# A change to a kernel

A Trainium2 kernel in raw Bass. Each change is traced through the code before it is run; then its result is given, and at the end why.

## The inputs

From the reference program:

~~~python
kernel_name = 'mk_gnn_preln_d2_gnn_r8_6b074a'
~~~

The reference program's inputs, by name, type and shape:

~~~text
x: float32 [1250, 512]
src: int32 [21250]
dst: int32 [21250]
edge_attr_128: float32 [21250, 128]
L0_gnn_Wl0: float32 [512, 512]
L0_gnn_bl0: float32 [512]
L0_gnn_Wr0: float32 [512, 512]
L0_gnn_Wl1: float32 [512, 512]
L0_gnn_bl1: float32 [512]
L0_gnn_Wr1: float32 [512, 512]
L1_gnn_W1: float32 [512, 640]
L1_gnn_b1: float32 [512]
L1_gnn_W2: float32 [512, 512]
L1_gnn_b2: float32 [512]
L1_gnn_W_ih: float32 [1536, 512]
L1_gnn_W_hh: float32 [1536, 512]
L1_gnn_b_ih: float32 [1536]
L1_gnn_b_hh: float32 [1536]
L1_gnn_gamma: float32 [512]
L1_gnn_beta: float32 [512]
L1_gnn_run_mean: float32 [512]
L1_gnn_run_var: float32 [512]
~~~

## The kernel

This version passes the check below. Parts that the changes do not touch are left out, as marked.

~~~python
import concourse.bass as bass
from concourse import mybir
from contextlib import ExitStack
P = 128
N = 1250
D = 512
ED = 128
E = 21250
NT = -(-N // P)
NP = NT * P
LAST = N - (NT - 1) * P
KC = D // P
ET = -(-E // P)
FULL = E // P
TAIL = E - FULL * P
U = 3
TC = 172
ROWS2 = ET - P
# ... lines 19 to 27 stand in the diff
    if _n:
        JOBS.append(("g", _n - 1))
# ... lines 30 to 41 left out
JOB = {name: i for i, name in enumerate(JOBS)}
# ... lines 43 to 47 left out
def build_gnn(nc, x, src, dst, edge_attr, Wl0, bl0, Wr0, Wl1, bl1, Wr1, W1, b1, W2, b2, W_ih, W_hh,
              b_ih, b_hh, gamma, beta, run_mean, run_var, out, p_table, h_stash, xh_stash):
    f32, f32r, f16, i32 = mybir.dt.float32, mybir.dt.float32r, mybir.dt.float16, mybir.dt.int32
    ALU, ACT, AX = mybir.AluOpType, mybir.ActivationFunctionType, mybir.AxisListType
    weight_rows = {"Wl0": Wl0, "Wr0": Wr0, "Wl1": Wl1, "Wr1": Wr1, "W1a": W1, "W2": W2}
    for g, gate in enumerate("rzn"):
        weight_rows["ih_" + gate] = W_ih[g * D:(g + 1) * D, :]
        weight_rows["hh_" + gate] = W_hh[g * D:(g + 1) * D, :]
    with ExitStack() as ctx:
        KB = 1024
# ... lines 58 to 63 left out
        class Part:
            def __init__(self, start, nbytes):
                self.at, self.end = start, start + nbytes
            def __call__(self, name, shape, dt):
                size = mybir.dt.size(dt)
                for s in shape[1:]:
                    size *= s
                size += (-size) % 32
                t = nc.alloc_sbuf_tensor_at(name, shape, dt, offset=self.at)
                self.at += size
                assert self.at <= self.end, (name, self.at - self.end)
                return t
        def part(nbytes):
            return Part(region(nbytes), nbytes)
        misc = part(13 * KB + KB // 4)
        ident = misc("ident", [P, P], f32)
        cntb = Part(misc.at, 5 * KB)("cntb", [P, NP], f32)
        iota = misc("iota", [P, NP], f32)
        srcI = misc("srcI", [P, TC], i32)
        dstF = misc("dstF", [P, TC], f32)
        tab = misc("tab", [1, 32], i32)
        ea_row = misc("ea_row", [1, TC], i32)
        cnt = misc("cnt", [P, NT], f32)
        rcnt = misc("rcnt", [P, NT], f32)
        bn6 = misc("bn6", [P, NT, 6], f32)
        mv = misc("mv", [P, NT, 2], f32)
        ln = misc("ln", [P, 6, NT], f32)
        rstd = misc("rstd", [P, NT], f32)
        shift = misc("shift", [P, NT], f32)
        w1b_at = misc.at
        W1b_hi = misc("W1b_hi", [P, D], f32r)
        W1b_lo = misc("W1b_lo", [P, D], f32r)
        W1b_done = Part(w1b_at, 4 * KB)
# ... lines 97 to 106 stand in the diff
        slot["E"] = (W1b_hi, W1b_lo)
# ... lines 108 to 122 stand in the diff
        src_i = rows("src_i", [P, 2, P], i32)
        real_i = rows("real_i", [P, P], i32)
# ... lines 125 to 135 left out
        line = rows("line", [1, 8, 32], f32)
# ... lines 137 to 139 left out
        RT_lo = late("RT_lo", [P, KC, NP], f32r)
        late_at = late.at
# ... lines 142 to 151 stand in the diff
        h2 = before("h2", [P, NT, D], f32)
        gru = Part(late_at, 30 * KB)
        slot["C"] = (gru("slotC_hi", [P, KC, D], f32r), gru("slotC_lo", [P, KC, D], f32r))
        ta = [gru(f"ta{j}", [P, D], f32) for j in range(2)]
        tb = [gru(f"tb{j}", [P, D], f32) for j in range(2)]
        tc = [gru(f"tc{j}", [P, D], f32) for j in range(2)]
# ... lines 158 to 163 stand in the diff
        ht = [tmps(f"ht{j}", [P, D], f32) for j in range(2)]
        va = [tmps(f"va{j}", [P, D], f32) for j in range(2)]
        za = [tmps(f"za{j}", [P, D], f32) for j in range(2)]
# ... lines 167 to 169 left out
        tf = [gates(f"tf{j}", [P, D], f32) for j in range(2)]
        bias = part(10 * KB)
# ... lines 172 to 175 left out
        G_b = bias("G_b", [P, D], f32)
        B_b = bias("B_b", [P, D], f32)
# ... lines 178 to 180 left out
        psA = [ctx.enter_context(nc.psum_tensor(f"psA{q}", [P, 3 * D], f32)) for q in range(2)]
        psT = [ctx.enter_context(nc.psum_tensor(f"psT{q}", [P, D], f32)) for q in range(2)]
        bank = [psA[b // 3][:, (b % 3) * D:(b % 3 + 1) * D] for b in range(6)]
        names = """idx_zero idx_loaded x_loaded const rows_f ends_made tables ends_bcast tile_tables
# ... lines 185 to 195 stand in the diff
        h_loaded = [ctx.enter_context(nc.semaphore(f"s_h_loaded{j}")) for j in range(2)]
        xh_loaded = [ctx.enter_context(nc.semaphore(f"s_xh_loaded{j}")) for j in range(2)]
        out_stored = [ctx.enter_context(nc.semaphore(f"s_out_stored{j}")) for j in range(2)]
        block = ctx.enter_context(nc.Block())
        def chunk_visits(eng, c):
            base = eng.value_load(tab[0:1, c:c + 1], min_val=-U * 700, max_val=ET)
            v0 = eng.value_load(tab[0:1, 16 + c:17 + c], min_val=1, max_val=700)
            v1 = eng.value_load(tab[0:1, 17 + c:18 + c], min_val=2, max_val=700)
            return base, v0, v1
        def first_tile(eng, v, base):
            return nc.s_assert_within(eng.snap(v * U + base), 0, TC - U,
                                      skip_runtime_bounds_check_because="the tile tables bound the visits")
        @block.sync
        def _(sp):
# ... lines 210 to 217 left out
            sp.dma_start(real_i[0:FULL - P, :], dst[P * P:FULL * P].rearrange("(t p) -> t p", p=P))\
              .then_inc(S["idx_loaded"], 16)
            sp.dma_start(real_i[FULL - P:FULL - P + 1, :], dst[E - P:E].unsqueeze(0)).then_inc(S["idx_loaded"], 16)
            def stage_weights(w):
                if STAGED.index(w):
                    sp.wait_ge(S["tr_pe"], LAST_JOB[STAGED[STAGED.index(w) - 1]] + 1)
# ... lines 224 to 230 stand in the diff
            sp.dma_start(b2col[:, :], b2.rearrange("(k p) -> p k", p=P), allow_slow_non_contiguous=True)\
              .then_inc(S["bias_loaded"], 16)
            for w in STAGED[1:5]:
                stage_weights(w)
            stage_weights("W2")
# ... lines 236 to 263 stand in the diff
                sp.sem_inc(S["sp_gate"], 1)
                for j in range(U):
                    sp.dma_start(ea[j][:, :], edge_attr[0:P, :]).then_inc(ea_loaded[j], 16)
# ... lines 267 to 290 left out
        def _(pool):
            chain = [0]
            def link(ins):
                chain[0] += 1
                ins.then_inc(S["pool_chain"], 1)
                pool.wait_ge(S["pool_chain"], chain[0])
# ... lines 297 to 310 left out
            pool.memset(xt[:, NT - 1, :], 0.0).then_inc(S["const"], 1)
            pool.iota(iota16[:, :], pattern=[[1, NP]], base=0, channel_multiplier=0,
                      allow_small_or_imprecise_dtypes=True)
# ... lines 314 to 345 stand in the diff
            for j in range(U):
                pool.wait_ge(S["q_used"], end * U + (j + 1))
                pool.sem_inc(S["gate"], 1)
# ... lines 349 to 356 left out
            for n in range(NT):
                pool.wait_ge(S["n_made"], n + 1)
                pool.wait_ge(h_loaded[n % 2], 16 * (n // 2 + 1))
                if n >= 2:
# ... lines 361 to 374 stand in the diff
            def hi_part(name, k):
# ... lines 376 to 382 stand in the diff
                    o = W1b_hi[:, :]
# ... lines 384 to 393 stand in the diff
                else:
# ... lines 395 to 417 stand in the diff
                act.wait_ge(S["z_made"], n + 1)
                if n >= 2:
                    act.wait_ge(S["tr_pe"], JOB[("g", n - 2)] + 1)
                act.activation(ht[n % 2][:, :], za[n % 2][:, :], ACT.Relu).then_inc(S["g_made"], 1)
                if n:
                    hi_part("g", n - 1)
            hi_part("g", NT - 1)
            for n in range(NT):
# ... lines 426 to 446 stand in the diff
            def hi_of_edges(v):
                act.wait_ge(S["ea_T"], v + 1)
                act.wait_ge(S["q_done"], U * v)
                act.activation(eaT_hi[:, :, :], bank[5][:, 0:U * P].rearrange("p (j e) -> p j e", j=U),
                               ACT.Copy).then_inc(S["ea_hi"], 1)
# ... lines 452 to 459 stand in the diff
            for c in range(NT):
                base, v0, v1 = chunk_visits(act, c)
# ... lines 462 to 464 left out
                act.wait_ge(S["R_done"], c + 1)
# ... lines 466 to 471 stand in the diff
            for n in range(KC):
                hi_part("hh_r", n)
# ... lines 474 to 498 left out
        def _(dve):
            chain = [0]
            def link(ins):
                chain[0] += 1
                ins.then_inc(S["dve_chain"], 1)
                dve.wait_ge(S["dve_chain"], chain[0])
# ... lines 505 to 532 left out
            dve.tensor_copy(srcI[:, :], psT[0][:, 256:256 + TC])
            dve.tensor_copy(srcF[:, :], psT[0][:, 256:256 + TC]).then_inc(S["tile_tables"], 1)
            dve.wait_ge(S["reach_T"], 1)
            dve.tensor_copy(line[0:1, 0, 0:NT], psT[1][0:1, 0:NT])
            link(dve.tensor_copy(line[0:1, 1, 0:NT], psT[1][0:1, 16:16 + NT]))
            link(dve.tensor_tensor(line[0:1, 2, 0:NT], line[0:1, 1, 0:NT], line[0:1, 0, 0:NT], ALU.subtract))
            link(dve.tensor_scalar(line_i[0:1, 0, 0:NT], line[0:1, 2, 0:NT], float(U - 1), 43691.0, ALU.add, ALU.mult))
            link(dve.tensor_scalar(line_i[0:1, 1, 0:NT], line_i[0:1, 0, 0:NT], 17, None, ALU.logical_shift_right))
            link(dve.tensor_copy(line[0:1, 3, 16:16 + NT], line_i[0:1, 1, 0:NT]))
# ... lines 542 to 549 left out
            def ln_finish(k):
                dve.tensor_scalar(ln[:, 0, :], mv[:, :, 1], EPS, None, ALU.add).then_inc(S["ln_stats"], 1)
                dve.wait_ge(S["ln_sqrt"], k + 1)
                link(dve.reciprocal(ln[:, 2, :], ln[:, 1, :]))
                link(dve.tensor_tensor(ln[:, 3, :], ln[:, 2, :], ln[:, 2, :], ALU.mult))
                link(dve.tensor_tensor(ln[:, 4, :], ln[:, 3, :], ln[:, 0, :], ALU.mult))
                link(dve.tensor_scalar(ln[:, 5, :], ln[:, 4, :], -0.5, 1.5, ALU.mult, ALU.add))
# ... lines 557 to 588 stand in the diff
                    hi, lo = W1b_hi[:, :], W1b_lo[:, :]
# ... lines 590 to 596 stand in the diff
            dve.wait_ge(S["tab_ready"], 1)
            dve.wait_ge(S["tile_tables"], 1)
            for c in range(NT):
                base, v0, v1 = chunk_visits(dve, c)
                with dve.Fori(v0, v1) as v:
# ... lines 602 to 619 stand in the diff
                    dve.wait_ge(S["g_made"], n - 1)
                link(dve.tensor_tensor(va[n % 2][:, :], bank[4 + n % 2], (bl0_b, bl1_b)[layer][:, :], ALU.add))
                dve.scalar_tensor_tensor(za[n % 2][:, :], bank[2 + n % 2], rcnt[:, n:n + 1], va[n % 2][:, :],
                                         ALU.mult, ALU.add).then_inc(S["z_made"], 1)
# ... lines 624 to 629 left out
            lo_part("g", NT - 1)
# ... lines 631 to 645 stand in the diff
                lo_part("W2", k)
# ... lines 647 to 658 left out
            def lo_of_edges(v):
                dve.wait_ge(S["ea_hi"], v)
                dve.tensor_tensor(eaT_lo[:, :, :], bank[5][:, 0:U * P].rearrange("p (j e) -> p j e", j=U),
                                  eaT_hi[:, :, :].bitcast(f32), ALU.subtract).then_inc(S["ea_lo"], 1)
            def add_gathered(v):
                for j in range(U):
# ... lines 665 to 675 stand in the diff
            for c in range(NT):
                base, v0, v1 = chunk_visits(dve, c)
                with dve.Fori(v0, v1) as v:
                    t = first_tile(dve, v, base)
                    dve.wait_ge(S["summed"], v * U + U)
                    for j in range(U):
                        last = dve.tensor_scalar(hot[j][:, :], iota[:, c * P:(c + 1) * P],
# ... lines 683 to 688 left out
            lo_part("R", NT - 1)
# ... lines 690 to 699 stand in the diff
                last = dve.tensor_copy(cntb[:, q * D:q * D + w], bank[q][:, 0:w])
            last.then_inc(S["cntb_out"], 1)
# ... lines 702 to 749 left out
            def z_finish(n):
# ... lines 751 to 753 left out
                   .then_inc(S["z_mul"], 1)
# ... lines 755 to 761 stand in the diff
                   .then_inc(S["z_out"], 1)
# ... lines 763 to 771 left out
        def _(pe):
# ... lines 773 to 787 left out
            def job(name, k):
                j = JOB[(name, k)]
                if j >= 2:
                    pe.wait_ge(S["tr_lo"], j - 1)
                if name in STAGED and k == 0:
                    pe.wait_ge(S["staged"], 16 * (STAGED.index(name) + 1))
                for b in range(KC):
                    if name == "h" or name == "g":
                        i = ht[k % 2][:, b * P:(b + 1) * P]
                    elif name == "h2":
                        i = h2[:, k, b * P:(b + 1) * P]
                    elif name == "R":
                        i = Rtmp[k % 2][:, b * P:(b + 1) * P]
                    elif name == "W1b":
                        i = stage[:, b, D:D + ED]
                    else:
                        i = stage[:, b, k * P:(k + 1) * P]
                    last = pe.transpose(psT[j % 2][:, b * P:(b + 1) * P], i, ident[:, :])
                last.then_inc(S["tr_pe"], 1)
            def product(o, lhs, rhs, start=True, stop=True):
                for kc in range(KC):
                    for p, (a, b) in enumerate(((0, 0), (0, 1), (1, 0))):
                        last = pe.matmul(o, lhs[a](kc), rhs[b](kc), start=start and kc == 0 and p == 0,
# ... lines 811 to 817 stand in the diff
            pe.wait_ge(S["tab_ready"], 1)
            pe.wait_ge(S["const"], 2)
# ... lines 820 to 825 stand in the diff
                A = psA[c % 2]
                for q in range(3):
                    pe.matmul(A[:, q * D:(q + 1) * D], zeros16[:, 0:P], zeros16[:, :], start=True, stop=False)
                base, v0, v1 = chunk_visits(pe, c)
# ... lines 830 to 835 stand in the diff
                        pe.matmul(A[:, NP:NP + 1], hot_dst[j][:, :], ones16[:, :], start=False, stop=False)\
                          .then_inc(S["hot_used"], 1)
# ... lines 838 to 867 stand in the diff
                product_sv(0, n)
# ... lines 869 to 905 left out
            def multiply_edges(v):
                pe.wait_ge(S["ea_lo"], v + 1)
                for j in range(U):
                    pe.wait_ge(S["q_used"], v * U + (j + 1))
                    pe.matmul(bank[j], eaT_hi[:, j, :], W1b_hi[:, :], start=True, stop=False)
                    pe.matmul(bank[j], eaT_hi[:, j, :], W1b_lo[:, :], start=False, stop=False)
# ... lines 912 to 918 stand in the diff
            pe.sem_inc(S["q_done"], U)
# ... lines 920 to 926 stand in the diff
            for c in range(NT):
                if c >= 2:
                    pe.wait_ge(S["R_out"], c - 1)
                R = bank[3 + c % 2]
                pe.matmul(R, zeros[:, 0:P], zeros[:, :], start=True, stop=False)
                base, v0, v1 = chunk_visits(pe, c)
                with pe.Fori(v0, v1) as v:
                    multiply_edges(v + 1)
                    transpose_edges(v + 2)
# ... lines 936 to 942 stand in the diff
                    job("R", c - 1)
            pe.wait_ge(S["R_out"], NT)
# ... lines 945 to 951 stand in the diff
            w2 = slot[SLOT["W2"]]
# ... lines 953 to 998 left out
def kernel(**inputs):
# ... lines 1000 to 1005 left out
    for name in _INS:
        a = _np.ascontiguousarray(inputs[name])
        arrays[f"in_{name}"] = a
        args.append(nc.dram_tensor(f"in_{name}", a.shape, _mybir.dt.from_np(a.dtype), kind="ExternalInput").ap())
    f32 = _mybir.dt.float32
    args.append(nc.dram_tensor("out_0", (N, D), f32, kind="ExternalOutput").ap())
    args.append(nc.dram_tensor("p_table", (NP, D), f32, kind="Internal").ap())
    args.append(nc.dram_tensor("h_stash", (P, NT, D), f32, kind="Internal").ap())
    args.append(nc.dram_tensor("xh_stash", (P, NT, D), f32, kind="Internal").ap())
# ... lines 1015 to 1017 left out
~~~

## The check

Each version is built for the chip and then run in the instruction-level simulator with its race detector on. The run must end, and the outputs must be finite and agree with the reference within bounds. A version can fail by a data race, a semaphore race, a deadlock, NaN or inf, wrong values, a read of memory that it has not written, or a refusal by the build. The simulator fills memory that was never written with NaN and refuses most reads of bytes that still belong to an earlier tile.

## Change 1, to the kernel above

~~~diff
--- before.py
+++ after.py
@@ -19,9 +19,11 @@
 EPS = 1e-5
 JOBS = []
 for _c in range(NT):
-    JOBS.append(("h", _c))
-    if _c < 8:
+    if _c < 2 * KC:
         JOBS.append((("Wl0", "Wr0")[_c // KC], _c % KC))
+    if _c:
+        JOBS.append(("h", _c - 1))
+JOBS.append(("h", NT - 1))
 for _n in range(NT):
     if _n < KC:
         JOBS.append(("Wl1", _n))
@@ -97,10 +99,16 @@
         bin_b = W1b_done("bin_b", [P, D], f32)
         bhn_b = W1b_done("bhn_b", [P, D], f32)
         b2col = misc("b2col", [P, KC], f32)
-        idx = [misc(f"idx{j}", [P, 1], i32) for j in range(U)]
+        idx = misc("idx", [P, U], i32)
+        sums = misc("sums", [P, 3, NT], f32)
+        most = misc("most", [P, 2], f32)
+        ones_col = misc("ones_col", [P, 1], f32)
+        many = misc("many", [1, 1], i32)
         feat = part(40 * KB)
-        hT_hi = feat("hT_hi", [P, KC, NP], f32r)
-        hT_lo = feat("hT_lo", [P, KC, NP], f32r)
+        feat_at = feat.at
+        hT_hi = feat("hT_hi", [P, NT, D], f32r)
+        hT_lo = feat("hT_lo", [P, NT, D], f32r)
+        x1 = Part(feat_at, 20 * KB)("x1", [P, NT, D], f32)
         slots = part(32 * KB)
         slot = {s: (slots(f"slot{s}_hi", [P, KC, D], f32r), slots(f"slot{s}_lo", [P, KC, D], f32r))
                 for s in "AB"}
@@ -108,15 +116,19 @@
         stage = part(10 * KB)("stage", [P, KC, D + ED], f32)
         big = region(70 * KB)
         sage = Part(big, 70 * KB)
+        at_at = sage.at
         AT = sage("AT", [P, NT, NP], f32)
+        AT_r = Part(at_at, 50 * KB)("AT_r", [P, NT, NP], f32r)
         u_at = sage.at
-        u = sage("u", [P, NT, D], f32)
+        u_hi = sage("u_hi", [P, NT, D], f32r)
+        u_all = Part(u_at, 20 * KB)("u_all", [P, NT, D], f32)
         hots = Part(u_at, 20 * KB)
         hot_src = [hots(f"hot_src{j}", [P, NP], f16) for j in range(U)]
         hot_dst = [hots(f"hot_dst{j}", [P, P], f16) for j in range(U)]
         iota16 = hots("iota16", [P, NP], f16)
         srcF = hots("srcF", [P, TC], f32)
         ones16 = hots("ones16", [P, 1], f16)
+        dcol = hots("dcol", [P, U], f32)
         zeros16 = hots("zeros16", [P, D], f16)
         rows = Part(big, 50 * KB)
         dst_i = rows("dst_i", [P, 2, P], i32)
@@ -142,10 +154,12 @@
         edge = Part(late_at, 30 * KB)
         gathered = [edge(f"gathered{j}", [P, D], f32) for j in range(U)]
         msg = [edge(f"msg{j}", [P, D], f32) for j in range(U)]
+        msg_hi = edge("msg_hi", [P, D], f32r)
+        msg_lo = edge("msg_lo", [P, D], f32r)
         ea = [edge(f"ea{j}", [P, ED], f32) for j in range(U)]
         eaT_hi = edge("eaT_hi", [P, U, P], f32r)
         eaT_lo = edge("eaT_lo", [P, U, P], f32r)
-        hot = [edge(f"hot{j}", [P, P], f32) for j in range(U)]
+        hot = [edge(f"hot{j}", [P, P], f32r if j == 0 else f32) for j in range(U)]
         Rtmp = [edge(f"Rtmp{j}", [P, D], f32) for j in range(2)]
         zeros = edge("zeros", [P, D], f16)
         before = Part(big, 20 * KB)
@@ -158,6 +172,7 @@
         xs = part(20 * KB)
         x_at = xs.at
         xt = xs("xt", [P, NT, D], f32)
+        u_lo = Part(x_at, 20 * KB)("u_lo", [P, NT, D], f32r)
         rn = Part(x_at, 20 * KB)("rn", [P, NT, D], f32)
         tmps = part(12 * KB)
         tmp_at = tmps.at
@@ -185,11 +200,13 @@
             reach_made reach_T tab_ready hot_ready hot_used counts_done counts_out counts_in ln_stats ln_sqrt ln_ready
             h_made staged tr_pe tr_hi tr_lo u_done u_out sv_done sv_read z_made g_made x1_made
             h2_made p_done p_made xh_made h_stored xh_stored bias_loaded bias_sqrt bias_made
+            dst_made dcol_made idx_free msg_lo u_lo u_whole many_sum many_count many_ready sums_made
             ea_T ea_hi ea_lo q_done q_used msg_made hot_made summed gate idx_made
             R_done R_out diag_made cntb_done cntb_out agg_done agg_f agg_hi agg_lo
             r_done r_sum r_made n_done n_hn n_mul n_bias n_sum n_made z_done z_sum z_gate z_diff z_mul
-            z_new z_scaled z_out dve_chain act_chain pool_chain sp_gate gate_bias n_bias_loaded""".split()
+            z_base z_out dve_chain act_chain pool_chain sp_gate gate_bias n_bias_loaded""".split()
         S = {n: ctx.enter_context(nc.semaphore("s_" + n)) for n in names}
+        x_again = [ctx.enter_context(nc.semaphore(f"s_x_again{j}")) for j in range(2)]
         p_stored = [ctx.enter_context(nc.semaphore(f"s_p_stored{j}")) for j in range(2)]
         ea_loaded = [ctx.enter_context(nc.semaphore(f"s_ea_loaded{j}")) for j in range(U)]
         p_gathered = [ctx.enter_context(nc.semaphore(f"s_p_gathered{j}")) for j in range(U)]
@@ -224,7 +241,9 @@
                 rows_of = weight_rows[w]
                 sp.dma_start(stage[:, :, 0:rows_of.shape[1]], rows_of.rearrange("(b p) k -> p b k", p=P))\
                   .then_inc(S["staged"], 16)
+            sp.wait_ge(S["idx_loaded"], 16 * 8)
             stage_weights("Wl0")
+            sp.wait_ge(S["x_loaded"], 32)
             for t, a in ((bl0_b, bl0), (bl1_b, bl1), (b1_b, b1), (G_b, run_var), (B_b, beta),
                          (za[0], gamma), (za[1], run_mean)):
                 sp.dma_start(t[:, :], a.partition_broadcast(P)).then_inc(S["bias_loaded"], 16)
@@ -236,28 +255,28 @@
             for n in range(NT):
                 sp.wait_ge(S["p_made"], n + 1)
                 sp.dma_start(p_table[n * P:(n + 1) * P, :], va[n % 2][:, :]).then_inc(p_stored[n % 2], 16)
+            for j in range(2):
+                sp.wait_ge(p_stored[j], 16 * (NT // 2))
+            stage_weights("ih_r")
             sp.wait_ge(S["h2_made"], NT)
             sp.dma_start(h_stash[:, :, :], h2[:, :, :]).then_inc(S["h_stored"], 16)
             sp.wait_ge(S["xh_made"], NT)
             sp.dma_start(xh_stash[:, :, :], xt[:, :, :]).then_inc(S["xh_stored"], 16)
-            for j in range(2):
-                sp.wait_ge(p_stored[j], 16 * (NT // 2))
             for t, a in ((br_b, b_ih[0:D]), (bz_b, b_ih[D:2 * D]), (va[0], b_hh[0:D]), (va[1], b_hh[D:2 * D])):
                 sp.dma_start(t[:, :], a.partition_broadcast(P)).then_inc(S["gate_bias"], 16)
-            stage_weights("ih_r")
-            stage_weights("hh_r")
             sp.wait_ge(S["tab_ready"], 1)
-            sp.wait_ge(S["h_stored"], 16)
             sp.wait_ge(S["counts_in"], 1)
             for c in range(NT):
                 base, v0, v1 = chunk_visits(sp, c)
                 with sp.Fori(v0, v1) as v:
                     t = first_tile(sp, v, base)
+                    row = [sp.value_load(ea_row[0:1, bass.ds(t + j, 1)], min_val=0, max_val=E - P) for j in range(U)]
                     sp.wait_ge(S["ea_T"], v)
                     sp.sem_inc(S["sp_gate"], 1)
                     for j in range(U):
-                        row = sp.value_load(ea_row[0:1, bass.ds(t + j, 1)], min_val=0, max_val=E - P)
-                        sp.dma_start(ea[j][:, :], edge_attr[bass.ds(row, P), :]).then_inc(ea_loaded[j], 16)
+                        sp.dma_start(ea[j][:, :], edge_attr[bass.ds(row[j], P), :]).then_inc(ea_loaded[j], 16)
+                if c == 0:
+                    stage_weights("hh_r")
             end = sp.value_load(tab[0:1, 16 + NT:17 + NT], min_val=2, max_val=700)
             for k in range(2):
                 sp.wait_ge(S["ea_T"], end + k)
@@ -314,32 +333,50 @@
             pool.iota(iota[:, :], pattern=[[1, NP]], base=0, channel_multiplier=0,
                       allow_small_or_imprecise_dtypes=True)
             pool.memset(ones16[:, :], 1.0)
+            pool.memset(ones_col[:, :], 1.0)
             pool.memset(zeros16[:, :], 0.0).then_inc(S["const"], 1)
             link(pool.iota(ea_row[:, :], pattern=[[P, TC]], base=0, channel_multiplier=0))
             link(pool.tensor_scalar(ea_row[:, :], ea_row[:, :], E - P, None, ALU.min))
             pool.memset(tab[0:1, 28:32], 0).then_inc(S["counts_in"], 1)
-            pool.wait_ge(S["bias_made"], 1)
-            for n in range(NT):
-                pool.wait_ge(S["h2_made"], n + 1)
-                link(pool.tensor_tensor(xt[:, n, :], xt[:, n, :], h2[:, n, :], ALU.add))
-                pool.tensor_tensor(xt[:, n, :], xt[:, n, :], B_b[:, :], ALU.add).then_inc(S["xh_made"], 1)
-            pool.wait_ge(p_stored[0], 16 * (NT // 2))
-            pool.wait_ge(p_stored[1], 16 * (NT // 2))
-            pool.wait_ge(S["h_stored"], 16)
-            pool.memset(zeros[:, :], 0.0).then_inc(S["const"], 1)
-            def gather(j):
-                pool.indirect_dma_start(
-                    out=gathered[j][:, :], out_offset=None, in_=p_table[:, :],
-                    in_offset=bass.IndirectOffsetOnAxis(ap=idx[j][:, 0:1], axis=0)).then_inc(p_gathered[j], 16)
+            pool.wait_ge(S["tab_ready"], 1)
+            pool.wait_ge(S["tile_tables"], 1)
             for c in range(NT):
                 base, v0, v1 = chunk_visits(pool, c)
                 with pool.Fori(v0, v1) as v:
                     t = first_tile(pool, v, base)
+                    pool.wait_ge(S["dst_made"], v * U)
+                    pool.sem_inc(S["gate"], 1)
+                    pool.tensor_copy(dcol[:, :], dstF[:, bass.ds(t, U)]).then_inc(S["dcol_made"], 1)
+                    pool.wait_ge(S["dcol_made"], v)
+                    pool.sem_inc(S["gate"], 1)
+                    for j in range(U):
+                        pool.wait_ge(S["hot_used"], v * U + (j + 1))
+                        pool.sem_inc(S["gate"], 1)
+                        pool.tensor_scalar(hot_dst[j][:, :], iota16[:, c * P:(c + 1) * P],
+                                           dcol[:, j:j + 1], None, ALU.is_equal)\
+                            .then_inc(S["dst_made"], 1)
+            for n in range(NT):
+                pool.wait_ge(S["h2_made"], n + 1)
+                pool.tensor_tensor(xt[:, n, :], x1[:, n, :], h2[:, n, :], ALU.add).then_inc(S["xh_made"], 1)
+            pool.memset(zeros[:, :], 0.0).then_inc(S["const"], 1)
+            pool.wait_ge(p_stored[0], 16 * (NT // 2))
+            pool.wait_ge(p_stored[1], 16 * (NT // 2))
+            def gather(j):
+                pool.indirect_dma_start(
+                    out=gathered[j][:, :], out_offset=None, in_=p_table[:, :],
+                    in_offset=bass.IndirectOffsetOnAxis(ap=idx[:, j:j + 1], axis=0),
+                    engine_sem=S["idx_free"]).then_inc(p_gathered[j], 16)
+            for c in range(NT):
+                base, v0, v1 = chunk_visits(pool, c)
+                with pool.Fori(v0, v1) as v:
+                    t = first_tile(pool, v, base)
+                    pool.wait_ge(S["idx_free"], v * U)
+                    pool.sem_inc(S["gate"], 1)
+                    pool.tensor_copy(idx[:, :], srcI[:, bass.ds(t, U)]).then_inc(S["idx_made"], 1)
+                    pool.wait_ge(S["idx_made"], v)
+                    pool.sem_inc(S["gate"], 1)
                     for j in range(U):
                         pool.wait_ge(S["q_used"], v * U + (j + 1))
-                        pool.sem_inc(S["gate"], 1)
-                        pool.tensor_copy(idx[j][:, :], srcI[:, bass.ds(t + j, 1)]).then_inc(S["idx_made"], 1)
-                        pool.wait_ge(S["idx_made"], v * U + (j + 1))
                         pool.sem_inc(S["gate"], 1)
                         gather(j)
             end = pool.value_load(tab[0:1, 16 + NT:17 + NT], min_val=2, max_val=700)
@@ -361,14 +398,15 @@
                     pool.wait_ge(S["z_mul"], n - 1)
                 pool.tensor_tensor(td[n % 2][:, :], te[n % 2][:, :], rn[:, n, :], ALU.subtract)\
                     .then_inc(S["z_diff"], 1)
+                pool.wait_ge(xh_loaded[n % 2], 16 * (n // 2 + 1))
+                pool.tensor_tensor(tf[n % 2][:, :], tf[n % 2][:, :], B_b[:, :], ALU.add).then_inc(S["z_base"], 1)
         @block.scalar
         def _(act):
             act.wait_ge(S["const"], 1)
+            act.wait_ge(S["idx_loaded"], 16 * 8)
             act.dma_start(xt[:, 0:NT - 1, :], x[0:(NT - 1) * P, :].rearrange("(n p) d -> p n d", p=P))\
                .then_inc(S["x_loaded"], 16)
             act.dma_start(xt[0:LAST, NT - 1, :], x[(NT - 1) * P:N, :]).then_inc(S["x_loaded"], 16)
-            act.wait_ge(S["bias_sqrt"], 1)
-            act.activation(G_b[:, :], G_b[:, :], ACT.Sqrt).then_inc(S["bias_sqrt"], 1)
             def ln_root(k):
                 act.wait_ge(S["ln_stats"], k + 1)
                 act.activation(ln[:, 1, :], ln[:, 0, :], ACT.Sqrt).then_inc(S["ln_sqrt"], 1)
@@ -376,7 +414,7 @@
                 j = JOB[(name, k)]
                 act.wait_ge(S["tr_pe"], j + 1)
                 if name in ("h", "g", "h2"):
-                    o = hT_hi[:, :, k * P:(k + 1) * P]
+                    o = hT_hi[:, k, :]
                 elif name == "R":
                     o = RT_hi[:, :, k * P:(k + 1) * P]
                 elif name == "W1b":
@@ -384,10 +422,23 @@
                 else:
                     o = slot[SLOT[name]][0][:, k, :]
                 i = psT[j % 2][:, :]
-                if name in ("h", "g", "h2", "R"):
+                if name == "R":
                     i = i.rearrange("p (k n) -> p k n", k=KC)
                 act.activation(o, i, ACT.Copy).then_inc(S["tr_hi"], 1)
-            ln_root(0)
+            act.wait_ge(S["x_loaded"], 32)
+            for n in range(NT):
+                if n >= 2:
+                    act.wait_ge(S["sums_made"], n - 1)
+                act.activation(va[n % 2][:, :], xt[:, n, :], ACT.Copy, accum_out=sums[:, 0, n:n + 1])\
+                   .then_inc(S["sums_made"], 1)
+            act.wait_ge(S["sums_made"], NT)
+            act.activation(sums[:, 1, :], sums[:, 0, :], ACT.Copy, scale=-1.0 / D).then_inc(S["sums_made"], 1)
+            act.wait_ge(S["sums_made"], NT + 1)
+            for n in range(NT):
+                if n >= 2:
+                    act.wait_ge(S["sums_made"], NT + n)
+                act.activation(va[n % 2][:, :], xt[:, n, :], ACT.Square, bias=sums[:, 1, n:n + 1],
+                               accum_out=sums[:, 2, n:n + 1]).then_inc(S["sums_made"], 1)
             def make_h(c):
                 if c < 2:
                     act.wait_ge(S["ln_ready"], 1)
@@ -395,23 +446,29 @@
                     act.wait_ge(S["tr_pe"], JOB[("h", c - 2)] + 1)
                 act.activation(ht[c % 2][:, :], xt[:, c, :], ACT.Relu, bias=shift[:, c:c + 1],
                                scale=rstd[:, c:c + 1]).then_inc(S["h_made"], 1)
-            make_h(0)
-            make_h(1)
             for c in range(NT):
                 act.wait_ge(S["counts_done"], c + 1)
                 act.activation(AT[:, :, c * P:(c + 1) * P],
                                psA[c % 2][:, 0:NP].rearrange("p (s d) -> p s d", s=NT), ACT.Copy)
                 act.activation(cnt[:, c:c + 1], psA[c % 2][:, NP:NP + 1], ACT.Copy).then_inc(S["counts_out"], 1)
-                hi_part("h", c)
-                if c < 8:
+                if c < 2 * KC:
                     hi_part(("Wl0", "Wr0")[c // KC], c % KC)
-                if c + 2 < NT:
-                    make_h(c + 2)
+                if c == 0:
+                    ln_root(0)
+                    make_h(0)
+                    make_h(1)
+                else:
+                    hi_part("h", c - 1)
+                    if c + 1 < NT:
+                        make_h(c + 1)
+            hi_part("h", NT - 1)
             def u_out(layer, n):
                 act.wait_ge(S["u_done"], layer * NT + n + 1)
-                act.activation(u[:, n, :], bank[n % 2], ACT.Copy).then_inc(S["u_out"], 1)
+                act.activation(u_hi[:, n, :], bank[n % 2], ACT.Copy).then_inc(S["u_out"], 1)
             for n in range(NT):
                 u_out(0, n)
+            act.wait_ge(S["bias_sqrt"], 1)
+            act.activation(G_b[:, :], G_b[:, :], ACT.Sqrt).then_inc(S["bias_sqrt"], 1)
             for n in range(NT):
                 if n < KC:
                     hi_part("Wl1", n)
@@ -426,21 +483,32 @@
                 if n < KC:
                     hi_part("Wr1", n)
                 u_out(1, n)
-            for n in range(KC):
-                hi_part("W1a", n)
-            hi_part("W1b", 0)
+            def reload_x(n):
+                act.dma_start(ht[n % 2][0:P if n < NT - 1 else LAST, :], x[n * P:min((n + 1) * P, N), :])\
+                   .then_inc(x_again[n % 2], 16)
+            reload_x(0)
+            reload_x(1)
+            for n in range(NT):
+                if n < KC:
+                    hi_part("W1a", n)
+                if n == KC:
+                    hi_part("W1b", 0)
+                if n + 2 < NT:
+                    act.wait_ge(S["x1_made"], n + 1)
+                    reload_x(n + 2)
             for n in range(KC):
                 hi_part("W2", n)
             ln_root(1)
             act.wait_ge(S["ln_ready"], 2)
             def make_h2(n):
-                act.activation(h2[:, n, :], xt[:, n, :], ACT.Relu, bias=shift[:, n:n + 1],
+                act.activation(h2[:, n, :], x1[:, n, :], ACT.Relu, bias=shift[:, n:n + 1],
                                scale=rstd[:, n:n + 1]).then_inc(S["h2_made"], 1)
             make_h2(0)
             make_h2(1)
             for n in range(NT):
                 if n + 2 < NT:
                     make_h2(n + 2)
+                act.wait_ge(S["xh_made"], n + 1)
                 hi_part("h2", n)
             for n in range(KC):
                 hi_part("ih_r", n)
@@ -452,8 +520,8 @@
             def relu_messages(v):
                 for j in range(U):
                     act.wait_ge(S["q_used"], v * U + (U + j + 1))
-                    act.activation(msg[j][:, :], msg[j][:, :], ACT.Relu).then_inc(S["msg_made"], 1)
-            act.wait_ge(S["h_stored"], 16)
+                    act.activation(msg[j][:, :] if j else msg_hi[:, :], msg[j][:, :], ACT.Relu)\
+                       .then_inc(S["msg_made"], 1)
             hi_of_edges(1)
             hi_of_edges(2)
             relu_messages(1)
@@ -466,6 +534,8 @@
                 if c >= 2:
                     act.wait_ge(S["tr_pe"], JOB[("R", c - 2)] + 1)
                 act.activation(Rtmp[c % 2][:, :], bank[3 + c % 2], ACT.Copy).then_inc(S["R_out"], 1)
+                if c == 1:
+                    act.wait_ge(S["h_stored"], 16)
                 if c:
                     hi_part("R", c - 1)
             hi_part("R", NT - 1)
@@ -557,32 +627,11 @@
                 link(dve.tensor_tensor(rstd[:, :], ln[:, 5, :], ln[:, 2, :], ALU.mult))
                 dve.scalar_tensor_tensor(shift[:, :], mv[:, :, 0], -1.0, rstd[:, :], ALU.mult, ALU.mult)\
                    .then_inc(S["ln_ready"], 1)
-            dve.wait_ge(S["bias_loaded"], 16 * 8)
-            link(dve.tensor_scalar(za[1][:, :], za[1][:, :], -1.0, None, ALU.mult))
-            link(dve.tensor_scalar(G_b[:, :], G_b[:, :], EPS, None, ALU.add))
-            dve.tensor_copy(va[0][:, :], G_b[:, :]).then_inc(S["bias_sqrt"], 1)
-            dve.wait_ge(S["x_loaded"], 32)
-            for n in range(NT):
-                last = dve.bn_stats(bn6[:, n, :], xt[:, n, :])
-            link(last)
-            for n in range(NT):
-                last = dve.bn_aggr(mv[:, n, :], bn6[:, n, :])
-            link(last)
-            dve.wait_ge(S["bias_sqrt"], 2)
-            link(dve.reciprocal(va[1][:, :], G_b[:, :]))
-            link(dve.tensor_tensor(G_b[:, :], va[1][:, :], va[1][:, :], ALU.mult))
-            link(dve.tensor_tensor(G_b[:, :], G_b[:, :], va[0][:, :], ALU.mult))
-            link(dve.tensor_scalar(G_b[:, :], G_b[:, :], -0.5, 1.5, ALU.mult, ALU.add))
-            link(dve.tensor_tensor(G_b[:, :], G_b[:, :], va[1][:, :], ALU.mult))
-            link(dve.tensor_tensor(G_b[:, :], G_b[:, :], za[0][:, :], ALU.mult))
-            link(dve.tensor_tensor(za[1][:, :], za[1][:, :], G_b[:, :], ALU.mult))
-            dve.tensor_tensor(B_b[:, :], B_b[:, :], za[1][:, :], ALU.add).then_inc(S["bias_made"], 1)
-            ln_finish(0)
             def lo_part(name, k):
                 j = JOB[(name, k)]
                 dve.wait_ge(S["tr_hi"], j + 1)
                 if name in ("h", "g", "h2"):
-                    hi, lo = (t[:, :, k * P:(k + 1) * P] for t in (hT_hi, hT_lo))
+                    hi, lo = (t[:, k, :] for t in (hT_hi, hT_lo))
                 elif name == "R":
                     hi, lo = (t[:, :, k * P:(k + 1) * P] for t in (RT_hi, RT_lo))
                 elif name == "W1b":
@@ -590,7 +639,7 @@
                 else:
                     hi, lo = (t[:, k, :] for t in slot[SLOT[name]])
                 i = psT[j % 2][:, :]
-                if name in ("h", "g", "h2", "R"):
+                if name == "R":
                     i = i.rearrange("p (k n) -> p k n", k=KC)
                 dve.tensor_tensor(lo, i, hi.bitcast(f32), ALU.subtract).then_inc(S["tr_lo"], 1)
             dve.wait_ge(S["const"], 2)
@@ -602,18 +651,55 @@
                     t = first_tile(dve, v, base)
                     for j in range(U):
                         dve.wait_ge(S["hot_used"], v * U + (j + 1))
-                        dve.tensor_scalar(hot_dst[j][:, :], iota16[:, c * P:(c + 1) * P],
-                                          dstF[:, bass.ds(t + j, 1)], None, ALU.is_equal)
                         dve.tensor_scalar(hot_src[j][:, :], iota16[:, :], srcF[:, bass.ds(t + j, 1)], None,
                                           ALU.is_equal).then_inc(S["hot_ready"], 1)
-                if c:
-                    lo_part("h", c - 1)
-                    if c - 1 < 8:
-                        lo_part(("Wl0", "Wr0")[(c - 1) // KC], (c - 1) % KC)
+                if 0 < c <= 2 * KC:
+                    lo_part(("Wl0", "Wr0")[(c - 1) // KC], (c - 1) % KC)
+                if c == 0:
+                    dve.wait_ge(S["sums_made"], 2 * NT + 1)
+                    dve.tensor_scalar(mv[:, :, 0], sums[:, 1, :], -1.0, None, ALU.mult)
+                    link(dve.tensor_scalar(mv[:, :, 1], sums[:, 2, :], 1.0 / D, None, ALU.mult))
+                    ln_finish(0)
+                if c >= 2:
+                    lo_part("h", c - 2)
+            lo_part("h", NT - 2)
             lo_part("h", NT - 1)
             dve.wait_ge(S["counts_out"], NT)
+            dve.tensor_reduce(most[:, 0:1], cnt[:, :], AX.X, ALU.max)
             link(dve.tensor_scalar(rcnt[:, :], cnt[:, :], 1.0, None, ALU.max))
-            link(dve.reciprocal(rcnt[:, :], rcnt[:, :]))
+            link(dve.tensor_scalar(most[:, 1:2], most[:, 0:1], 4096.0, None, ALU.is_gt))
+            dve.reciprocal(rcnt[:, :], rcnt[:, :]).then_inc(S["many_sum"], 1)
+            dve.wait_ge(S["many_count"], 1)
+            dve.tensor_copy(many[:, :], psT[0][0:1, 0:1]).then_inc(S["many_ready"], 1)
+            def u_whole(layer):
+                dve.wait_ge(S["u_lo"], (layer + 1) * NT)
+                with dve.If(exact):
+                    for n in range(NT):
+                        dve.tensor_tensor(u_all[:, n, :], u_hi[:, n, :].bitcast(f32), u_lo[:, n, :].bitcast(f32),
+                                          ALU.add)
+                dve.drain().then_inc(S["u_whole"], 1)
+            def u_lo_of(layer, n):
+                dve.wait_ge(S["u_out"], layer * NT + n + 1)
+                dve.tensor_tensor(u_lo[:, n, :], bank[n % 2], u_hi[:, n, :].bitcast(f32), ALU.subtract)\
+                   .then_inc(S["u_lo"], 1)
+            dve.wait_ge(S["many_ready"], 1)
+            exact = dve.value_load(many[0:1, 0:1], min_val=0, max_val=P)
+            for n in range(NT):
+                u_lo_of(0, n)
+            u_whole(0)
+            dve.wait_ge(S["bias_loaded"], 16 * 8)
+            link(dve.tensor_scalar(G_b[:, :], G_b[:, :], EPS, None, ALU.add))
+            dve.tensor_scalar(za[1][:, :], za[1][:, :], -1.0, None, ALU.mult)
+            dve.tensor_copy(va[0][:, :], G_b[:, :]).then_inc(S["bias_sqrt"], 1)
+            dve.wait_ge(S["bias_sqrt"], 2)
+            link(dve.reciprocal(va[1][:, :], G_b[:, :]))
+            link(dve.tensor_tensor(G_b[:, :], va[1][:, :], va[1][:, :], ALU.mult))
+            link(dve.tensor_tensor(G_b[:, :], G_b[:, :], va[0][:, :], ALU.mult))
+            link(dve.tensor_scalar(G_b[:, :], G_b[:, :], -0.5, 1.5, ALU.mult, ALU.add))
+            link(dve.tensor_tensor(G_b[:, :], G_b[:, :], va[1][:, :], ALU.mult))
+            link(dve.tensor_tensor(G_b[:, :], G_b[:, :], za[0][:, :], ALU.mult))
+            link(dve.tensor_tensor(za[1][:, :], za[1][:, :], G_b[:, :], ALU.mult))
+            link(dve.tensor_tensor(B_b[:, :], B_b[:, :], za[1][:, :], ALU.add))
             def sage_sum(layer, n):
                 dve.wait_ge(S["sv_done"], layer * NT + n + 1)
                 if layer == 0 and n >= 2:
@@ -631,15 +717,20 @@
             for n in range(NT):
                 if n < KC:
                     lo_part("Wr1", n)
+                u_lo_of(1, n)
+            u_whole(1)
             for n in range(NT):
                 sage_sum(1, n)
                 dve.wait_ge(S["z_made"], NT + n + 1)
-                link(dve.scalar_tensor_tensor(xt[:, n, :], za[n % 2][:, :], 0.0, xt[:, n, :], ALU.max, ALU.add))
+                dve.wait_ge(x_again[n % 2], 16 * (n // 2 + 1))
+                dve.scalar_tensor_tensor(x1[:, n, :], za[n % 2][:, :], 0.0, ht[n % 2][:, :], ALU.max, ALU.add)\
+                   .then_inc(S["x1_made"], 1)
+                dve.wait_ge(S["x1_made"], n + 1)
                 if n < KC:
                     lo_part("W1a", n)
                 if n == KC:
                     lo_part("W1b", 0)
-                link(dve.bn_stats(bn6[:, n, :], xt[:, n, :]))
+                link(dve.bn_stats(bn6[:, n, :], x1[:, n, :]))
                 last = dve.bn_aggr(mv[:, n, :], bn6[:, n, :])
             link(last)
             for k in range(KC):
@@ -665,11 +756,15 @@
                     dve.wait_ge(S["q_done"], v * U + (j + 1))
                     dve.wait_ge(S["summed"], v * U + (j + 1))
                     dve.wait_ge(p_gathered[j], v * 16)
+                    if j == 0:
+                        dve.wait_ge(S["msg_lo"], v)
                     dve.tensor_tensor(msg[j][:, :], bank[j], gathered[j][:, :], ALU.add).then_inc(S["q_used"], 1)
+                dve.wait_ge(S["msg_made"], v * U + 1)
+                dve.scalar_tensor_tensor(msg_lo[:, :], msg[0][:, :], 0.0, msg_hi[:, :].bitcast(f32),
+                                         ALU.max, ALU.subtract).then_inc(S["msg_lo"], 1)
             dve.wait_ge(S["gate_bias"], 64)
             dve.tensor_tensor(br_b[:, :], br_b[:, :], va[0][:, :], ALU.add)
             link(dve.tensor_tensor(bz_b[:, :], bz_b[:, :], va[1][:, :], ALU.add))
-            dve.wait_ge(S["h_stored"], 16)
             lo_of_edges(1)
             lo_of_edges(2)
             add_gathered(1)
@@ -690,10 +785,10 @@
             for c in range(NT):
                 if c >= 2:
                     dve.wait_ge(S["cntb_done"], c - 1)
-                dve.tensor_scalar(hot[c % 2][:, :], ident[:, :], cnt[:, c:c + 1], None, ALU.mult)\
+                dve.tensor_scalar(hot[1 + c % 2][:, :], ident[:, :], cnt[:, c:c + 1], None, ALU.mult)\
                    .then_inc(S["diag_made"], 1)
                 if c == 0:
-                    dve.memset(hot[2][:, :], 1.0).then_inc(S["diag_made"], 1)
+                    dve.memset(Rtmp[0][:, 0:P], 1.0).then_inc(S["diag_made"], 1)
             for q in range(3):
                 w = min(D, NP - q * D)
                 dve.wait_ge(S["cntb_done"], min(NT, KC * (q + 1)))
@@ -755,7 +850,7 @@
                 dve.wait_ge(S["z_mul"], n + 1)
                 link(dve.tensor_tensor(tb[n % 2][:, :], tb[n % 2][:, :], rn[:, n, :], ALU.add))
                 link(dve.tensor_tensor(tb[n % 2][:, :], tb[n % 2][:, :], G_b[:, :], ALU.mult))
-                dve.wait_ge(xh_loaded[n % 2], 16 * (n // 2 + 1))
+                dve.wait_ge(S["z_base"], n + 1)
                 if n >= 2:
                     dve.wait_ge(out_stored[n % 2], 16 * (n // 2))
                 dve.tensor_tensor(tc[n % 2][:, :], tb[n % 2][:, :], tf[n % 2][:, :], ALU.add)\
@@ -811,7 +906,9 @@
                                          stop=stop and kc == KC - 1 and p == 2)
                 return last
             def nodes(t, n):
-                return tuple((lambda kc, y=y: y[:, kc, n * P:(n + 1) * P]) for y in t)
+                if t is RT:
+                    return tuple((lambda kc, y=y: y[:, kc, n * P:(n + 1) * P]) for y in t)
+                return tuple((lambda kc, y=y: y[:, n, kc * P:(kc + 1) * P]) for y in t)
             def weights(name):
                 return tuple((lambda kc, y=y: y[:, kc, :]) for y in slot[SLOT[name]])
             hT, RT = (hT_hi, hT_lo), (RT_hi, RT_lo)
@@ -820,6 +917,7 @@
             pe.wait_ge(S["tile_tables"], 1)
             pe.sem_inc(S["hot_used"], 2 * U)
             pe.sem_inc(S["hot_ready"], U)
+            pe.sem_inc(S["dst_made"], U)
             for c in range(NT):
                 if c >= 2:
                     pe.wait_ge(S["counts_out"], c - 1)
@@ -830,6 +928,7 @@
                 with pe.Fori(v0, v1) as v:
                     for j in range(U):
                         pe.wait_ge(S["hot_ready"], v * U + (j + 1))
+                        pe.wait_ge(S["dst_made"], v * U + (j + 1))
                         for s in range(NT):
                             pe.matmul(A[:, s * P:(s + 1) * P], hot_src[j][:, s * P:(s + 1) * P], hot_dst[j][:, :],
                                       start=False, stop=False)
@@ -838,30 +937,46 @@
                 for q in range(3):
                     last = pe.matmul(A[:, q * D:(q + 1) * D], zeros16[:, 0:P], zeros16[:, :], start=False, stop=True)
                 last.then_inc(S["counts_done"], 1)
-                pe.wait_ge(S["h_made"], c + 1)
-                job("h", c)
-                if c < 8:
+                if c < 2 * KC:
                     job(("Wl0", "Wr0")[c // KC], c % KC)
+                if c:
+                    pe.wait_ge(S["h_made"], c)
+                    job("h", c - 1)
+            pe.wait_ge(S["h_made"], NT)
+            job("h", NT - 1)
             def product_u(layer, n):
                 i = layer * NT + n
                 if i >= 2:
-                    pe.wait_ge(S["u_out"], i - 1)
+                    pe.wait_ge(S["u_lo"], i - 1)
                 if n < 1 or layer == 0:
                     pe.wait_ge(S["tr_lo"], JOB[(("h", "g")[layer], NT - 1)] + 1)
                 product(bank[n % 2], nodes(hT, n), weights(f"Wl{layer}")).then_inc(S["u_done"], 1)
             def product_sv(layer, n):
                 i = layer * NT + n
                 if n == 0:
-                    pe.wait_ge(S["u_out"], (layer + 1) * NT)
+                    pe.wait_ge(S["u_whole"], layer + 1)
                     pe.wait_ge(S["tr_lo"], LAST_JOB[f"Wr{layer}"] + 1)
                 if i >= 2:
                     pe.wait_ge(S["z_made"], i - 1)
-                for s in range(NT):
-                    pe.matmul(bank[2 + n % 2], AT[:, s, n * P:(n + 1) * P], u[:, s, :], start=s == 0, stop=s == NT - 1)
+                o = bank[2 + n % 2]
+                with pe.If(exact):
+                    for s in range(NT):
+                        pe.matmul(o, AT[:, s, n * P:(n + 1) * P], u_all[:, s, :], start=s == 0, stop=s == NT - 1)
+                with pe.Else():
+                    for s in range(NT):
+                        pe.matmul(o, AT_r[:, s, n * P:(n + 1) * P], u_hi[:, s, :], start=s == 0, stop=False)
+                        pe.matmul(o, AT_r[:, s, n * P:(n + 1) * P], u_lo[:, s, :], start=False, stop=s == NT - 1)
                 product(bank[4 + n % 2], nodes(hT, n), weights(f"Wr{layer}")).then_inc(S["sv_done"], 1)
             pe.wait_ge(S["counts_out"], NT)
             for n in range(NT):
                 product_u(0, n)
+                if n == 1:
+                    pe.wait_ge(S["many_sum"], 1)
+                    pe.wait_ge(S["tr_lo"], JOB[("h", NT - 1)] + 1)
+                    pe.matmul(psT[0][0:1, 0:1], most[:, 1:2], ones_col[:, :], start=True, stop=True)\
+                      .then_inc(S["many_count"], 1)
+            pe.wait_ge(S["many_ready"], 1)
+            exact = pe.value_load(many[0:1, 0:1], min_val=0, max_val=P)
             for n in range(NT):
                 if n < KC:
                     job("Wl1", n)
@@ -912,7 +1027,6 @@
                     pe.matmul(bank[j], eaT_lo[:, j, :], W1b_hi[:, :], start=False, stop=True)\
                       .then_inc(S["q_done"], 1)
             pe.wait_ge(S["p_made"], NT)
-            pe.wait_ge(S["h_stored"], 16)
             pe.wait_ge(S["const"], 3)
             pe.sem_inc(S["ea_T"], 1)
             pe.sem_inc(S["ea_lo"], 1)
@@ -920,7 +1034,8 @@
             pe.sem_inc(S["q_used"], 2 * U)
             pe.sem_inc(S["summed"], 2 * U)
             pe.sem_inc(S["msg_made"], U)
-            pe.sem_inc(S["idx_made"], U)
+            pe.sem_inc(S["idx_free"], U)
+            pe.sem_inc(S["msg_lo"], 1)
             transpose_edges(1)
             multiply_edges(1)
             transpose_edges(2)
@@ -936,7 +1051,13 @@
                     pe.wait_ge(S["hot_made"], v)
                     for j in range(U):
                         pe.wait_ge(S["msg_made"], v * U + (j + 1))
-                        pe.matmul(R, hot[j][:, :], msg[j][:, :], start=False, stop=False).then_inc(S["summed"], 1)
+                        if j == 0:
+                            pe.wait_ge(S["msg_lo"], v + 1)
+                            pe.matmul(R, hot[0][:, :], msg_hi[:, :], start=False, stop=False)
+                            last = pe.matmul(R, hot[0][:, :], msg_lo[:, :], start=False, stop=False)
+                        else:
+                            last = pe.matmul(R, hot[j][:, :], msg[j][:, :], start=False, stop=False)
+                        last.then_inc(S["summed"], 1)
                 pe.matmul(R, zeros[:, 0:P], zeros[:, :], start=False, stop=True).then_inc(S["R_done"], 1)
                 if c:
                     pe.wait_ge(S["R_out"], c)
@@ -945,7 +1066,7 @@
             job("R", NT - 1)
             for c in range(NT):
                 pe.wait_ge(S["diag_made"], c + 2)
-                pe.matmul(bank[c // KC][:, (c % KC) * P:(c % KC + 1) * P], hot[2][:, :], hot[c % 2][:, :],
+                pe.matmul(bank[c // KC][:, (c % KC) * P:(c % KC + 1) * P], Rtmp[0][:, 0:P], hot[1 + c % 2][:, :],
                           start=True, stop=True).then_inc(S["cntb_done"], 1)
             for k in range(KC):
                 job("hh_r", k)
~~~

### Trace

**Step 1. The diff, in order.**
- JOBS: W jobs precede `("h", c-1)`; `h 9` comes last.
- misc: `idx` becomes [P,U]; `sums`, `most`, `ones_col`, `many` are new. feat: hT becomes [P,NT,D]; `x1` overlays hT_hi.
- sage: `AT_r` aliases AT; `u_hi`, `u_all`, `dcol` are new; `u_lo` overlays xt. edge: `msg_hi`, `msg_lo`; `hot[0]` is f32r.
- Semaphores: ten new names, `z_base`, `x_again`; `z_new`, `z_scaled` go.
- SP: loads wait on idx/x; h_stored waits thin out; row loads move up; hh_r is staged after chunk 0.
- Pool: builds hot_dst, xh from x1, one idx copy per visit, `tf += B_b`.
- ACT: sums for the layer norm, u_hi, x reload into ht, msg_hi, an h_stored wait at c == 1.
- DVE: bias math moves; u_lo, u_whole, x1, msg_lo, and the `most` test.
- PE: `exact` branches, split products, Rtmp[0] as the ones operand.

**Step 2. Space.** misc: ident 512, iota 5120, srcI/dstF/ea_row 3*704 = 2112, tab 128, cnt and rcnt 128, bn6 256, mv 96, ln 256, rstd and shift 128, W1b 4096, b2col 32, idx 32, sums 128, most/ones_col/many 96. The total is 13120, under 13568. edge: 6144+6144+4096+1536+3072+1536+4096+1024 = 27648 of 30720. hots: 7680+768+2560+704+32+32+1024 = 12800 of 20480. sage is 51200+20480 = exactly 70 KB, which `assert self.at <= self.end` allows.

**Step 3. Job order.** JOBS is W0, W1, h0, W2, h1 ... W7, h6, h7, h8, h9. PE issues W_c then h(c-1), and h9 at the end. ACT does the same. DVE does W(c-1), h(c-2), then h8, h9. Can PE starve? W_c has index 2c-1 and waits for tr_lo 2c-2; h(c-1) waits for 2c-1. DVE posts 2c-1 by the end of chunk c (c = 2: W0, W1, h0 = 3). At c = 8, h7 (index 15) needs 14 of 15 posted; h9 (17) needs 16, which lo h7 at c = 9 supplies.

**Step 4. Sums.** Pass one gives sums_made 10, the scale gives 11, pass two gives 21. At n = 2 of pass two, `NT + n` = 12 is the first Square done, so va[0] is free. DVE waits for 21 before mv. Variance is the sum of (x-mean)^2 over D. DVE reaches this at the end of chunk 0, and ACT needs `ln_stats` only after counts_out 1, so there is no cycle. va is next written by DVE in the bias math, later than 21.

**Step 5. hot_dst on Pool.** PE seeds dst_made 3 and hot_used 6. v = 1: dst_made 3 met, dcol_made 1, hot_used 4 met. PE waits for dst_made 4, the first Pool write. v = 2: dst_made 6, hot_used 7, after PE's last matmul on slot 0. v runs on over chunks, so later and last trips keep the formula. Is iota16 ready to Pool itself? The two `link`s on ea_row follow it, and core k reads only its own partitions. dstF is covered by `tile_tables`.

**Step 6. u and the exact flag.** Does DVE's `many_count` wait hang? PE issues the count matmul after product_u(0,1), and products 0 and 1 need no u_lo. psT[0] is free at tr_lo of h9; job Wl1 0 (index 18, psT[0]) comes after `many_ready`. `most[:, 1:2]` is linked before many_sum, and ones_col precedes `const` 2. Bank n%2 is read by ACT, then by DVE after u_out, and PE rewrites it after u_lo i-1, so no two engines meet there. u_hi overwrites the hots after the counting has ended. u_lo overwrites xt after h9 was made. Layer 1 writes follow u_done 11, which follows sv(0,9) in PE order; the Trainium skill's "TensorE: Matmul & The Clock Gate" states that matmuls complete in program order.

**Step 7. AT_r.** ACT writes AT as f32 and PE reads the same bytes as f32r. Counts are small integers, and the `4096.0` test routes larger ones to u_all. Whether the builder objects to an alias cannot be seen; the operands of each product share f32r.

**Step 8. Bias math.** Eight increments are b2col plus seven broadcasts. ACT's Sqrt comes after u_out(0,9); DVE arrives after u_whole(0), which needs only u_lo. va, za and ht are not yet used by sage_sum. Every dependent read is linked or behind `bias_sqrt` 2.

**Step 9. x1 over hT_hi.** Does x1[n] destroy operands of product_sv(1,n)? The new layout makes x1[:, n] the same bytes as hT_hi[:, n], and z_made NT+n+1 depends on sv_done for that n; other tiles stay intact. product_u(1,*) ended before. Rewriting by hi_part("h2", n) waits for `xh_made` n+1 and for the transpose of h2[n].

**Step 10. Reload.** reload_x(0) and (1) follow hi_part("g", 9), so PE has read ht. reload n+2 waits for x1_made n+1; DVE waits 16*(n//2+1), with one transfer in flight per semaphore. Tile 9 loads 98 rows; rows 98 to 127 hold finite tile 7 data and feed only padded nodes. ACT's W1b at n = 4 precedes reload 6; DVE's own lo W1b at n = 4 needs that PE job there already.

**Step 11. Edge loop.** Seeds: q_used 6, summed 6, msg_made 3, msg_lo 1, idx_free 3. v = 1: DVE adds three, giving q_used 9; ACT waits for 7 and writes msg_hi; DVE waits msg_made 4, writes msg_lo, giving 2; PE waits `v + 1` = 2. v = 2: DVE waits for summed 7, after both PE reads, so msg_hi (through q_used) and msg_lo are free. msg[0] is rewritten only at msg_lo 2. Could DVE's new wait close a cycle with ACT's hi_of_edges(3)? That needs PE's transpose(3) and multiply(2), which need ea_lo 3 and q_used 7 to 9, all posted before. idx: the copy for v = 2 waits for idx_free 6, one per gather through `engine_sem`, and the first for PE's seed.

**Step 12. Removed h_stored waits.** h2 lies in the first 20 KB of big. The edge buffers begin at late_at, past RT_lo, so they miss it. RT_hi's allocation is left out; if it sits first, ACT's `h_stored` wait before hi_part("R", 0) guards it. zeros is written after h2_made 10, when AT and u are dead. va is reloaded only after both p_stored waits.

**Step 13. Tail.** Rtmp[0] is memset after lo_part("R", 9), so job R 8 has read it; `diag_made` 2 covers ones and diagonal. tf gains B_b under xh_loaded, and DVE waits for `z_base`. B_b was linked long before.

**Step 14. nodes.** `t is RT` keeps the old indexing for RT. A GRU call with another tuple in [P,KC,NP] layout would break, but those lines are left out. The idx_loaded total of 8 is also left out.

**Step 15. Forecast.** No printed line leads to a failure. The riskiest access is x1 over hT_hi, closed by `dve.wait_ge(S["z_made"], NT + n + 1)`; next is msg_hi, closed by the summed wait behind q_used. What remains is in unseen lines and builder checks on f32r and `engine_sem`. The version is expected to pass.

Verdict before the run: it passes the check (chance of passing: 80 in 100).

### Result

The version read memory that it had not written, or went out of bounds.

~~~text
RuntimeError: Attempt to read data for sbuf tensor AT_r_82 (id: 39) accessed memory that's potentially conflicting with
  - AT_81 (line 74, 
~~~

## Trying a fix

The message says that a read through `AT_r_82` reached bytes conflicting with `AT_81`; id 39 belongs to `AT_r_82`, line 74 to `AT_81`, and the rest is cut. The change lays `AT_r` on AT's 50 KB. ACT writes every chunk through `AT`, and nothing writes `AT_r`. For ordinary counts `exact` is 0, so PE's Else branch reads `AT_r` while AT owns the bytes. `u_all` avoids this: DVE writes it before PE reads it. A repair must write `AT_r` in the Else case only: rounding AT at ACT's write would spoil the branch for counts above 4096. `u_whole(0)` fits, because DVE has waited for `counts_out` NT, holds `exact`, and PE waits for its increment. Layer 1 reuses the result.

~~~diff
--- before.py
+++ after.py
@@ -678,4 +678,8 @@
                         dve.tensor_tensor(u_all[:, n, :], u_hi[:, n, :].bitcast(f32), u_lo[:, n, :].bitcast(f32),
                                           ALU.add)
+                if layer == 0:
+                    with dve.Else():
+                        for s in range(NT):
+                            dve.tensor_copy(AT_r[:, s, :], AT[:, s, :])
                 dve.drain().then_inc(S["u_whole"], 1)
             def u_lo_of(layer, n):
~~~

Ten copies cover all NT by NP counts, each element onto its own address, so PE's Else reads find bytes written through `AT_r`; counts up to 4096 should survive the rounding. No space or semaphore count changes. The risks are the ordering of branch writes by the drain alone, a copy whose two names share bytes, and a second fault in the split products, the f32r operands or the edge loop. These leave a pass moderately likely. Chance of passing: 64 in 100.

The patched version failed with a data race.

~~~text
RaceCondition: Single-core race (core 0)
WRITE(idx_68) without proper synchronization with prior op READ(idx_68) that updates s_p_gathered0 to 16, but this WRITE only waited on s_p_gathered0 >= 0.
Prior Instruction I-2027 :  PL DMACopy out=[dt.float32@gathered0_114_set:[[512, 128], [1, 512]]] in=[dt.float32@p_table_set:[[512, 1280], [1, 512]], dt.int32@idx_68_set:[[3, 128], [1, 1]], R[Pool_last_index_2025]] queue=qPoolDynamic mode=Copy oob_is_err=True cce_op=AluOpType.bypass single_packet=False ant_dge_precooked=False  update:S[s_p_gathered0]+=16 update:S[s_idx_free]++1
Current Instruction I-2012 :  PL TensorCopy out=[dt.int32@idx_68_set:[[3, 128], [1, 3]]] in=[dt.int32@srcI_52_set:R[Pool_tmp_2017][[172, 128], [1, 3]]]  update:S[s_idx_made]++1
~~~

### A second try, on top of the first

The first fault is gone: the run now reaches the edge loop, and another fault that it hid shows. Pool's `tensor_copy` rewrites `idx` while the offset read of `gather(0)` is not proved finished. I-2027, the gather, adds 16 to `s_p_gathered0` at completion and 1 to `s_idx_free`; I-2012, the copy, has waited on that gather semaphore only for 0. The change made three `idx` tiles into one and guarded its reuse by `idx_free`, from `engine_sem`, which stands for no completion in the report. From visit 2 on, one copy overwrites the offsets of all U gathers, so all U completions are needed. After visit v each `p_gathered[j]` reaches 16 times v. Waiting for those at the body's end covers the next copy, across chunks too, and needs no v - 1.

~~~diff
--- before.py
+++ after.py
@@ -380,4 +380,7 @@
                         pool.sem_inc(S["gate"], 1)
                         gather(j)
+                    for j in range(U):
+                        pool.wait_ge(p_gathered[j], v * 16)
+                    pool.sem_inc(S["gate"], 1)
             end = pool.value_load(tab[0:1, 16 + NT:17 + NT], min_val=2, max_val=700)
             for j in range(U):
~~~

Each copy now follows the full count of every gather that reads `idx`, which is the order the report asks for. The counts match DVE's own `p_gathered` waits. No cycle arises: the gathers of visit v need only `q_used`, and their completion needs nothing further from Pool. One extra `gate` increment per visit is the only new count. Faults in the rest of the edge loop or the GRU lines, not yet reached, are the main risk. Chance of passing: 72 in 100.

The patched version passed the check.

The run confirms that both refusals are gone; the patched version was not run on a chip. The second patch puts the copy behind the completion of every gather that reads `idx`. The first gives the bytes a write under the name that PE reads; for small counts it likely leaves the values as they were, so there it mainly satisfies the ownership check. Given up: copying the next offsets while gathers are in flight; the last visit's wait guards no copy, and the `idx_free` wait is now spare. "the gathers of visit v need only `q_used`" is false: they also follow `idx_made`. The arm for counts above 4096 likely did not run, so its exactness is unproven.

## Why change 1 failed

The first rule comes from the stated check: bytes belong to the tensor under whose name they were last written. Ordering does not matter here, because `counts_out` puts ACT's writes first. Before the change ACT wrote `AT` and PE read it under that same name.

The second rule: the offsets of an indirect DMA may be rewritten only after a wait or an explicit GpSimd drain that proves the DMA complete, and the race detector takes the full count of `p_gathered[j]` as that proof. Before the change `idx[j]` was a tile of its own, and its copy stood behind `q_used` at `v * U + (j + 1)`. DVE raises that count only after `dve.wait_ge(p_gathered[j], v * 16)`, so Pool learned of the completion through DVE. The change moved the copy in front of the `q_used` waits and left it only `idx_free`. No printed line says at what point `engine_sem` raises that count, so the run does not show whether a chip could still be reading the offsets then.

On a chip likely only the checker objects to the read of `AT_r`: address and order are the same, and the `4096.0` test shows that small counts were meant to be exact.

The trace in hindsight. Step 7 had the right pair and dropped it: "Whether the builder objects to an alias cannot be seen". The builder was the wrong party to ask. The check itself says that the simulator refuses most reads of bytes that still belong to an earlier tile, and a search for a write under the name `AT_r` finds none. Elsewhere a change of dtype is made with `.bitcast(f32)`, which keeps the tensor.

Step 11 met the second fault and passed it: it let the copy for v = 2 go on `idx_free` 6 without asking whether that count proves the gathers complete. The old loop, which copied after `q_used`, shows what the new one lost.

Step 15 then said that no printed line leads to a failure, which both runs refute, and ranked x1 over `hT_hi` as riskiest, though x1 is written under its own name before each read. The space sums in step 2, the job indices in step 3 and the seeds in step 11 recount correctly. The patched version passed with them unchanged.

To carry over. When a change adds a second tensor at the address of an existing one, look for a write under the new name before its first read; a semaphore that orders the bytes does not satisfy a checker that tracks ownership by tensor. When a change moves a write ahead of a wait, list what that wait also proved, such as the completion of a DMA that reads the tile.
